# A change to a kernel

A Trainium2 kernel in raw Bass. Each change is traced through the code before it is run; then its result is given, and at the end why.

## The inputs

From the reference program:

~~~python
kernel_name = 'mk_gnn_resnorm_d2_gnn_r32_3a46ba'
~~~

The reference program's inputs, by name, type and shape:

~~~text
x: float32 [50000, 160]
src: int32 [25000]
dst: int32 [25000]
edge_attr_16: float32 [25000, 16]
edge_attr_4: float32 [25000, 4]
edge_attr_64: float32 [25000, 64]
node_vec1: float32 [50000, 1]
L0_gnn_lin1_ws: float32 [64, 64]
L0_gnn_lin1_wv: float32 [32, 32]
L0_gnn_fc_w1: float32 [64, 64]
L0_gnn_fc_w2: float32 [64, 224]
L0_gnn_sc_ws: float32 [64, 96]
L0_gnn_sc_wv: float32 [32, 32]
L0_gnn_lin2_ws: float32 [96, 96]
L0_gnn_lin2_wv: float32 [128, 32]
L1_gnn_Wfc1: float32 [16, 64]
L1_gnn_Wfc2: float32 [64, 192]
L1_gnn_Wsc0: float32 [64, 64]
L1_gnn_Wsc1: float32 [32, 32]
L1_gnn_Wl1_0: float32 [64, 64]
L1_gnn_Wl1_1: float32 [32, 32]
L1_gnn_Wl2_s: float32 [96, 64]
L1_gnn_Wl2_v: float32 [96, 32]
L1_gnn_Wa: float32 [96, 1]
~~~

## The kernel

This version passes the check below. Parts that the changes do not touch are left out, as marked.

~~~python
import math
import numpy as np
import concourse.bass as bass
from concourse import mybir
from contextlib import ExitStack
F32 = mybir.dt.float32
I32 = mybir.dt.int32
ALU = mybir.AluOpType
ACT = mybir.ActivationFunctionType
P = 128
N, E = 50000, 25000
S, V = 64, 32
D = S + 3 * V
M = S + 2 * V
PAIR = 2 * P
NP = -(-E // PAIR)
T = 4
GROUP = T * P
NG = -(-N // GROUP)
N_PAD = NG * GROUP
ROWS = N_PAD + PAIR
H = 64
EPS = 1e-5
WARM = [6, 6]
LAYERS = [
# ... lines 26 to 28 left out
def wait_count(eng, sem, n):
    if not isinstance(n, int) or n > 0:
        eng.wait_ge(sem, n)
def run_stages(eng, base, count, depth, stages):
    assert (count - depth) % 4 == 0
    for k in range(base, base + depth):
        for lag, f in stages:
            if k - lag >= base:
                f(k - lag, k - lag - base, (k - lag) % 4)
    with eng.Fori(base + depth, base + count - 3, 4) as i:
        for r in range(4):
            for lag, f in stages:
                f(i + (r - lag), i + (r - lag - base), (base + depth + r - lag) % 4)
    for k in range(base + count, base + count + depth):
        for lag, f in stages:
            if k - lag < base + count:
                f(k - lag, k - lag - base, (k - lag) % 4)
def landed(j, turn, ring, per=16):
    return (j - turn) * (per // ring) + per
def stored(n, turn):
    return 16 * len(range(turn, n, 4))
def program(nc, A, out):
    ctx = ExitStack()
    with ctx:
        def sb(name, shape, dt=F32):
            return ctx.enter_context(nc.sbuf_tensor(name, shape, dt))
        def two(name, shape, dt=F32):
            return [sb(f"{name}{u}", shape, dt) for u in range(2)] * 2
        def four(name, shape, dt=F32):
            return [sb(f"{name}{u}", shape, dt) for u in range(4)]
        def sem(name):
            return ctx.enter_context(nc.semaphore(name))
        def sem2(name):
            return [sem(f"{name}{u}") for u in range(2)] * 2
        def sem4(name):
            return [sem(f"{name}{u}") for u in range(4)]
        def dram(name, shape):
            return nc.dram_tensor(name, shape, F32, kind="Internal").ap()
        x1_rows = dram("x1_rows", (N_PAD, D))
        table = [dram(f"table{l}", (ROWS, LAYERS[l]["ROW"])) for l in range(2)]
        ident = sb("ident", [P, P])
# ... lines 70 to 79 left out
        earlier = sb("earlier", [P, PAIR])
        spare_row = sb("spare_row", [P, NP, 2])
        spare_i = sb("spare_i", [P, NP, 2], I32)
        minus_half = sb("minus_half", [P, T])
        quarter = sb("quarter", [P, T])
        dst_all = sb("dst_all", [P, NP * 2], I32)
        attr_all = sb("attr_all", [P, NP * 2, 6])
        ea_all = sb("ea_all", [P, NP * 2, 6])
# ... lines 88 to 111 left out
        is_later = two("is_later", [P, 2])
        step = two("step", [P, 2])
        junk = sb("junk", [P, 3 * P])
        xT = four("xT", [M, GROUP])
        zT = four("zT", [T * V, P])
        x1g = four("x1g", [P, T, D])
        x1z = two("x1z", [P, T, V])
        tab = four("tab", [P, T, 192])
        gate = two("gate", [P, T, 96])
        res = four("res", [P, T, D])
        stats = two("stats", [P, T, 6])
        mean2, apart, squares, apart2, var_in, var_e, neg_mean = [
            sb(n, [P, T]) for n in ("mean2", "apart", "squares", "apart2", "var_in", "var_e", "neg_mean")]
        rstd = four("rstd", [P, T])
        shift = four("shift", [P, T])
        y = four("y", [P, T, D])
        small = two("small", [P, T, 4])
        W1 = LAYERS[1]["ROW"]
        tab1 = [t_[:, :, :].rearrange("p t c -> p (t c)")[:, 0:T * W1].rearrange("p (t c) -> p t c", c=W1) for t_ in tab]
        ps = ctx.enter_context(nc.psum_tensor("ps", [P, 8 * 512], F32))
        def bank(b, n=512):
            return ps[:, b * 512:b * 512 + n]
        xgT_ps = bank(0, 384).rearrange("p (k e) -> p k e", k=3)
# ... lines 135 to 137 left out
        midT_ps = bank(4, 768).rearrange("p (k e) -> p k e", k=6)
        o_ps = [bank(6, 2 * (L["SO"] + 128)).rearrange("p (t c) -> p t c", t=2) for L in LAYERS]
        sum_ps = [bank(7, 2 * L["ROW"]).rearrange("p (t c) -> p t c", t=2) for L in LAYERS]
        n0_ps = [ps[:, u * 1024:(u + 1) * 1024].rearrange("p (b c) -> p b c", b=2)[:, :, 0:384]
                 .rearrange("p b (t c) -> p b t c", t=2) for u in range(2)]
        x0_ps = [bank(4 + 2 * u).rearrange("p (t c) -> p t c", t=T) for u in range(2)]
        z0_ps = [bank(5 + 2 * u, T * V).rearrange("p (t c) -> p t c", t=T) for u in range(2)]
        x1T_ps = [bank(2 * u) for u in range(2)]
        z1T_ps = [bank(2 * u + 1, P) for u in range(2)]
        n1_ps = [ps[:, (2 + u) * 1024:(3 + u) * 1024].rearrange("p (b c) -> p b c", b=2)[:, :, 0:2 * D]
                 .rearrange("p b (t c) -> p b t c", t=2) for u in range(2)]
        n0_ps, x0_ps, z0_ps, x1T_ps, z1T_ps, n1_ps = [b * 2 for b in (n0_ps, x0_ps, z0_ps, x1T_ps, z1T_ps, n1_ps)]
        s_w = sem("weights_loaded")
        s_all = sem("edge_arrays_loaded")
        s_fill = sem("weights_cleared")
# ... lines 153 to 193 left out
        s_nxT = sem4("turned_x_loaded")
        s_nx = sem4("node_inputs_loaded")
        s_z1 = sem("self_connection_added")
        s_nT = sem("nodes_turned")
        s_nTsb = sem("nodes_turned_copied")
        s_np = sem("self_connection_done")
        s_xb = sem("x_turned_back")
        s_added = sem("table_row_added")
        s_scgate = sem("gates_scaled")
        s_gate = sem("gates_ready")
        s_f = sem("gated_ready")
        s_res = sem("residual_ready")
        s_bn = sem("stats_ready")
        s_p1, s_p2, s_p3, s_p4 = [sem(f"variance_step{n}") for n in range(4)]
        s_rstd = sem("rstd_ready")
        s_shift = sem("shift_ready")
        s_y = sem("y_ready")
        s_store = sem4("y_stored")
        s_q1 = sem("count_step1")
        s_q2 = sem("count_step2")
        s_q3 = sem("count_step3")
# ... lines 215 to 217 left out
        for l, (w1, w2, l1s, l1v, scs, scv) in enumerate([
                ("L0_gnn_fc_w1", "L0_gnn_fc_w2", "L0_gnn_lin1_ws", "L0_gnn_lin1_wv", "L0_gnn_sc_ws", "L0_gnn_sc_wv"),
                ("L1_gnn_Wfc1", "L1_gnn_Wfc2", "L1_gnn_Wl1_0", "L1_gnn_Wl1_1", "L1_gnn_Wsc0", "L1_gnn_Wsc1")]):
            R = LAYERS[l]["R"]
# ... lines 222 to 224 left out
            SG = LAYERS[l]["SG"]
# ... lines 226 to 243 left out
        for l, w in ((0, wv), (1, wv1)):
            SO = LAYERS[l]["SO"]
# ... lines 246 to 258 left out
        for l in range(2):
            SG = LAYERS[l]["SG"]
# ... lines 261 to 267 left out
        def _(sp):
            sp.dma_start(dst_all[:, :], A["dst_col"]).then_inc(s_all, 16)
            sp.dma_start(attr_all[:, :, :].rearrange("p a b -> p (a b)"), A["attr6"]).then_inc(s_all, 16)
            sp.dma_start(a_all[:, :, :].rearrange("p g t -> p (g t)"), A["a_node"]).then_inc(s_all, 16)
            sp.wait_ge(s_fill, 1)
            for dst, src in loads:
                sp.dma_start(dst, src).then_inc(s_w, 16)
            for l in range(2):
                base = l * NP
                def load_src(j, m, u):
                    wait_count(sp, s_gather[u], landed(j - 4, u, 4, 32))
                    sp.dma_start(src_i[u][:, :], A["src_col"][bass.ds(m, 1)].rearrange("a p t -> p (a t)")).then_inc(s_src[u], 16)
                def load_attr(j, m, u):
                    wait_count(sp, s_hid, j - 3)
                    R2 = 2 * LAYERS[l]["R"]
                    sp.dma_start(attrT[u][0:R2, :], A[f"attrT{l}"][bass.ds(m, 1)].rearrange("a k e -> k (a e)")).then_inc(s_attr[u], 16)
                def load_dst_row(j, m, u):
                    wait_count(sp, s_same, j - 3)
                    sp.dma_start(dst_row[u][:, :], A["dst_row"][bass.ds(m, 1), :].partition_broadcast(P)).then_inc(s_drow[u], 16)
                def clear_table1(j, m, u):
                    sp.dma_start(table[1][bass.ds(m * GROUP, GROUP), :].rearrange("(p t) c -> p (t c)", t=T),
                                 zeros[:, 0:T * LAYERS[1]["ROW"]]).then_inc(s_zero[1], 16)
                assert NP == NG
                run_stages(sp, base, NP, 10, [(0, load_src), (0, load_attr), (4, load_dst_row)] + [(4, clear_table1)] * (l == 0))
                W = LAYERS[l]["ROW"]
                def load_turned(g, m, u):
                    wait_count(sp, s_xb, g - 3)
                    sp.dma_start(xT[u][:, :], A["xT"][bass.ds(m, 1)].rearrange("a k n -> k (a n)")).then_inc(s_nxT[u], 16)
                    sp.dma_start(zT[u][:, :], A["zT"][bass.ds(m, 1)].rearrange("a k n -> k (a n)")).then_inc(s_nxT[u], 16)
                def load_x1(g, m, u):
                    wait_count(sp, s_z1, g - 3 - NG)
                    sp.sem_inc(s_sptick, 1)
                    sp.dma_start(x1g[u][:, :, :].rearrange("p t c -> p (t c)"),
                                 x1_rows[bass.ds(m * GROUP, GROUP), :].rearrange("(p t) c -> p (t c)", t=T)).then_inc(s_nxT[u], 32)
                def load_table(g, m, u):
                    if isinstance(m, int) and m == 0:
                        for v in range(2):
                            sp.wait_ge(s_scat[v], (l + 1) * NP * 16)
                    wait_count(sp, s_res, g - 3)
                    sp.sem_inc(s_sptick, 1)
                    sp.dma_start(tab[u][:, :, :].rearrange("p t c -> p (t c)")[:, 0:T * W],
                                 table[l][bass.ds(m * GROUP, GROUP), :].rearrange("(p t) c -> p (t c)", t=T)).then_inc(s_nx[u], 16)
                if l == 0:
                    run_stages(sp, 0, NG, 10, [(0, load_turned), (2, load_table)])
                    sp.dma_start(table[1][N_PAD:ROWS, :].rearrange("(p t) c -> p (t c)", p=P),
                                 zeros[:, 0:2 * LAYERS[1]["ROW"]]).then_inc(s_zero[1], 16)
                else:
                    for u in range(4):
                        sp.wait_ge(s_store[u], stored(NG, u))
                    run_stages(sp, NG, NG, 10, [(0, load_x1), (2, load_table)])
            for u in range(4):
                sp.wait_ge(s_store[u], stored(2 * NG, u))
        @block.gpsimd
        def _(pool):
            nc.gpsimd.memset(ident[:, :], 0.0)
            nc.gpsimd.memset(earlier[:, :], 1.0)
            nc.gpsimd.memset(minus_half[:, :], -0.5)
            nc.gpsimd.memset(quarter[:, :], 0.25)
            nc.gpsimd.iota(spare_i[:, :, :], pattern=[[0, NP], [P, 2]], base=N_PAD, channel_multiplier=1).then_inc(s_step, 1)
            pool.wait_ge(s_step, 1)
            nc.gpsimd.affine_select(out=ident[:, :], in_=ident[:, :], compare_op=ALU.not_equal, fill=1.0,
                                    base=0, pattern=[[-1, P]], channel_multiplier=1)
# ... lines 330 to 332 left out
            for l in range(2):
                rows, width = (A["x_rows"], D + 1) if l == 0 else (x1_rows, D)
                def gather(j, m, u):
                    wait_count(pool, s_xgT, j - 3)
                    if l == 0:
                        wait_count(pool, s_ea, j - 3)
                    pool.wait_ge(s_src[u], landed(j, u, 4))
                    pool.sem_inc(s_ptick, 1)
                    for t in range(2):
                        pool.indirect_dma_start(
                            out=xg[u][:, t, 0:width], out_offset=None, in_=rows,
                            in_offset=bass.IndirectOffsetOnAxis(ap=src_i[u][:, t:t + 1], axis=0)).then_inc(s_gather[u], 16)
                def scatter(j, m, u):
                    wait_count(pool, s_sumsb, j + 1)
                    wait_count(pool, s_row, j + 1)
                    wait_count(pool, s_scat[(u + 1) % 2], landed(j - 1, (u + 1) % 2, 2, 32))
                    if isinstance(j, int) and j == l * NP:
                        pool.wait_ge(s_zero[l], 16 * (25 if l == 0 else NG + 1))
                    pool.sem_inc(s_ptick, 1)
                    W = LAYERS[l]["ROW"]
                    for t in range(2):
                        pool.indirect_dma_start(
                            out=table[l], out_offset=bass.IndirectOffsetOnAxis(ap=row_i[u][:, t:t + 1], axis=0),
                            in_=sums[u][:, t, 0:W], in_offset=None, compute_op=ALU.add).then_inc(s_scat[u], 16)
                if l == 1:
                    for u in range(4):
                        pool.wait_ge(s_store[u], stored(NG, u))
                run_stages(pool, l * NP, NP, 10, [(0, gather), (7, scatter)])
                def powers(g, m, u):
                    st = stats[u]
                    tt, ts = nc.gpsimd.tensor_tensor, nc.gpsimd.tensor_scalar
                    pool.wait_ge(s_bn, g + 1)
                    wait_count(pool, s_y, g - 3)
                    tt(mean2[:, :], st[:, :, 1], st[:, :, 4], ALU.add)
                    tt(apart[:, :], st[:, :, 1], st[:, :, 4], ALU.subtract)
                    tt(squares[:, :], st[:, :, 2], st[:, :, 5], ALU.add).then_inc(s_p1, 1)
                    pool.wait_ge(s_p1, g + 1)
                    tt(apart2[:, :], apart[:, :], apart[:, :], ALU.mult)
                    ts(neg_mean[:, :], mean2[:, :], -0.5, None, ALU.mult)
                    ts(var_in[:, :], squares[:, :], 1.0 / D, EPS, ALU.mult, ALU.add).then_inc(s_p2, 1)
                    pool.wait_ge(s_p2, g + 1)
                    tt(apart2[:, :], apart2[:, :], quarter[:, :], ALU.mult).then_inc(s_p3, 1)
                    pool.wait_ge(s_p3, g + 1)
                    tt(var_e[:, :], var_in[:, :], apart2[:, :], ALU.add).then_inc(s_p4, 1)
                    pool.wait_ge(s_p4, g + 1)
                    tt(rstd[u][:, :], var_e[:, :], minus_half[:, :], ALU.pow).then_inc(s_rstd, 1)
                    pool.wait_ge(s_rstd, g + 1)
                    tt(shift[u][:, :], neg_mean[:, :], rstd[u][:, :], ALU.mult).then_inc(s_shift, 1)
                def factor(g, m, u):
                    tt = nc.gpsimd.tensor_tensor
                    tb, q = tab1[u], small[u]
                    pool.wait_ge(s_q2, g + 1 - NG)
                    a_of = a_all[:, bass.ds(m, 1), :].rearrange("p g t -> p (g t)")
                    tt(q[:, :, 1], a_of, q[:, :, 1], ALU.mult).then_inc(s_q3, 1)
                    pool.wait_ge(s_q3, g + 1 - NG)
                    tt(q[:, :, 2], q[:, :, 1], tb[:, :, 0], ALU.mult).then_inc(s_q4, 1)
                    pool.wait_ge(s_q4, g + 1 - NG)
                    tt(q[:, :, 3], q[:, :, 2], q[:, :, 1], ALU.mult).then_inc(s_q5, 1)
                def scale_gates(g, m, u):
                    pool.wait_ge(s_gate, g + 1)
                    a = a_all[:, bass.ds(m, 1), :].rearrange("p g t -> p (g t)").unsqueeze(2).to_broadcast([P, T, 96])
                    nc.gpsimd.tensor_tensor(gate[u][:, :, :], gate[u][:, :, :], a, ALU.mult).then_inc(s_scgate, 1)
                if l == 0:
                    run_stages(pool, 0, NG, 10, [(0, scale_gates), (3, powers)])
                else:
                    run_stages(pool, NG, NG, 6, [(0, factor), (1, powers)])
        @block.tensor
        def _(pe):
            mm, turn = nc.tensor.matmul, nc.tensor.transpose
            pe.wait_ge(s_scaled, 1)
            pe.wait_ge(s_pconst, 1)
            for l in range(2):
                L = LAYERS[l]
                SO, R2 = L["SO"], 2 * L["R"]
                def turn_x(j, m, u):
                    pe.wait_ge(s_gather[u], landed(j, u, 4, 32))
                    pe.wait_ge(s_xz, j + 1)
                    wait_count(pe, s_xgTsb, j)
                    for t in range(2):
                        turn(xgT_ps[:, t, :], xg[u][:, t, 0:M], ident[:, :])
                    turn(xgT_ps[0:2 * V, 2, :], xz[u][:, :, :], ident[:, :]).then_inc(s_xgT, 1)
                def hidden(j, m, u):
                    pe.wait_ge(s_attr[u], landed(j, u, 4))
                    wait_count(pe, s_hidsb, j)
                    mm(hidT_ps, fc1[l][0:R2, :], attrT[u][0:R2, :], start=True, stop=True).then_inc(s_hid, 1)
                def first_map(j, m, u):
                    pe.wait_ge(s_xgTsb, j + 1)
                    wait_count(pe, s_hs, j)
                    pe.wait_ge(s_hidsb, j + 1)
                    for t in range(2):
                        mm(h_ps[:, t, 0:M], xgT[u][:, t, :], lin1_m[l][:, :], start=True, stop=True)
                    mm(h_ps[:, :, M:D], xgT[u][0:2 * V, 2, :], lin1_z[l][:, :], start=True, stop=True).then_inc(s_h, 1)
                def edge_weights(j, m, u):
                    wait_count(pe, s_mid, j)
                    for t in range(2):
                        q = slice(t * H, (t + 1) * H)
                        last = mm(w_ps[l][:, t, :], hidT[u][q, :], fc2[l][q, :], start=True, stop=True)
                    last.then_inc(s_wd, 1)
                def turn_mid(j, m, u):
                    pe.wait_ge(s_mid, j + 1)
                    wait_count(pe, s_midTsb, j)
                    for c in range(2):
                        for t in range(2):
                            last = turn(midT_ps[:, 2 * c + t, :], mid[u][:, t, c * P:(c + 1) * P], ident[:, :])
                    if L["cross"]:
                        for t in range(2):
                            last = turn(midT_ps[0:96, 4 + t, :], mid[u][:, t, 256:352], ident[:, :])
                    last.then_inc(s_midT, 1)
# ... lines 441 to 453 left out
                def sum_pair(j, m, u):
                    pe.wait_ge(s_ms, j + 1)
                    pe.wait_ge(s_mv, j + 1)
                    pe.wait_ge(s_same, j + 1)
                    wait_count(pe, s_sumsb, j)
                    mm(sum_ps[l][:, 0, :], same0[u][:, :], msg[l][u][:, 0, :], start=True, stop=False)
                    mm(sum_ps[l][:, 0, :], same1[u][:, 0:P], msg[l][u][:, 1, :], start=False, stop=True)
                    mm(sum_ps[l][:, 1, :], same1[u][:, P:PAIR], msg[l][u][:, 1, :], start=True, stop=True).then_inc(s_sum, 1)
                if l == 1:
                    pe.wait_ge(s_res, NG)
                run_stages(pe, l * NP, NP, 10, [(1, first_map), (0, hidden), (1, edge_weights), (0, turn_x),
                                                (3, second_map), (2, turn_mid), (5, sum_pair)])
                def self_connection(o, z, u, w_m, w_z):
                    for t in range(T):
                        mm(o[:, t // 2, t % 2, 0:z], xT[u][:, t * P:(t + 1) * P], w_m[:, :], start=True, stop=True)
                    for b in range(2):
                        last = mm(o[:, b, :, z:z + V], zT[u][:, :], w_z[:, b * 2 * V:(b + 1) * 2 * V], start=True, stop=True)
                    last.then_inc(s_np, 1)
                def nodes0(g, m, u):
                    pe.wait_ge(s_nxT[u], landed(g, u, 4, 32))
                    wait_count(pe, s_added, g - 1)
                    self_connection(n0_ps[u], 160, u, self_m[0], self_z[0])
                def turn_back(g, m, u):
                    wait_count(pe, s_res, g - 1)
                    for t in range(T):
                        turn(x0_ps[u][:, t, :], xT[u][:, t * P:(t + 1) * P], ident[:, :])
                    turn(z0_ps[u].rearrange("p t c -> p (t c)"), zT[u][:, :], ident[:, :]).then_inc(s_xb, 1)
                def turn1(g, m, u):
                    pe.wait_ge(s_nxT[u], landed(g, u, 4, 32))
                    pe.wait_ge(s_xz, g + 1 + 2 * NP - NG)
                    wait_count(pe, s_nTsb, g - 1 - NG)
                    for t in range(T):
                        turn(x1T_ps[u][:, t * P:(t + 1) * P], x1g[u][:, t, 0:M], ident[:, :])
                    turn(z1T_ps[u], x1z[u][:, :, :], ident[:, :]).then_inc(s_nT, 1)
                def nodes1(g, m, u):
                    pe.wait_ge(s_nTsb, g + 1 - NG)
                    wait_count(pe, s_z1, g - 1 - NG)
                    self_connection(n1_ps[u], M, u, self_m[1], self_z[1])
                pe.wait_ge(s_sumsb, (l + 1) * NP)
                for _ in range(WARM[l]):
                    mm(ps[:, 0:512], ident[:, :], zeros[:, 0:512], start=True, stop=True)
                if l == 0:
                    run_stages(pe, 0, NG, 6, [(0, nodes0), (1, turn_back)])
                else:
                    run_stages(pe, NG, NG, 6, [(0, turn1), (1, nodes1)])
        @block.scalar
        def _(act):
# ... lines 501 to 507 left out
            for l in range(2):
                L = LAYERS[l]
                SO, W = L["SO"], L["ROW"]
                def copy_h(j, m, u):
                    act.wait_ge(s_h, j + 1)
                    if not (isinstance(j, int) and j == (l + 1) * NP - 1):
                        act.wait_ge(s_hid, j + 2)
                    wait_count(act, s_mid, j - 1)
                    copy(hs[u][:, :, 0:D], h_ps[:, :, :])
                    copy(hs[u][:, :, D:D + 2 * V], h_ps[:, :, S:S + 2 * V]).then_inc(s_hs, 1)
                def hidden_act(j, m, u):
                    act.wait_ge(s_hid, j + 1)
                    wait_count(act, s_wd, j - 1)
                    nc.scalar.activation(hidT[u][:, :], hidT_ps, ACT.Silu).then_inc(s_hidsb, 1)
                def copy_z(j, m, u):
                    act.wait_ge(s_gather[u], landed(j, u, 4, 32))
                    wait_count(act, s_xgT, j - 1)
                    copy(xz[u][:, :, :], xg[u][:, :, M:D]).then_inc(s_xz, 1)
                def copy_xT(j, m, u):
                    act.wait_ge(s_xgT, j + 1)
                    wait_count(act, s_h, j - 1)
                    copy(xgT[u][:, 0:2, :], xgT_ps[:, 0:2, :])
                    copy(xgT[u][0:2 * V, 2, :], xgT_ps[0:2 * V, 2, :]).then_inc(s_xgTsb, 1)
                def copy_message(j, m, u):
                    act.wait_ge(s_o, j + 1)
                    wait_count(act, s_sum, j - 1)
                    copy(msg[l][u][:, :, 0:SO], o_ps[l][:, :, 0:SO]).then_inc(s_ms, 1)
                def copy_midT(j, m, u):
                    act.wait_ge(s_midT, j + 1)
                    wait_count(act, s_o, j - 1)
                    last = copy(midT[u][:, 0:4, :], midT_ps[:, 0:4, :])
                    if L["cross"]:
                        last = copy(midT[u][0:96, 4:6, :], midT_ps[0:96, 4:6, :])
                    last.then_inc(s_midTsb, 1)
                def copy_sums(j, m, u):
                    act.wait_ge(s_sum, j + 1)
                    wait_count(act, s_scat[u], landed(j - 2, u % 2, 2, 32))
                    copy(sums[u][:, :, 0:W], sum_ps[l][:, :, :]).then_inc(s_sumsb, 1)
                run_stages(act, l * NP, NP, 10, [(0, copy_z), (1, copy_h), (0, hidden_act), (0, copy_xT),
                                                 (3, copy_message), (2, copy_midT), (5, copy_sums)])
                def gates(g, m, u):
                    act.wait_ge(s_added, g + 1)
                    wait_count(act, s_f, g - 1)
                    for t in range(T):
                        a = a_all[:, bass.ds(m, 1), t:t + 1].rearrange("p g t -> p (g t)")
                        last = nc.scalar.activation(gate[u][:, t, :], tab[u][:, t, 0:96], ACT.Sigmoid, scale=a)
                    last.then_inc(s_gate, 1)
                def copy_z1(g, m, u):
                    act.wait_ge(s_nxT[u], landed(g, u, 4, 32))
                    wait_count(act, s_nT, g - 1 - NG)
                    copy(x1z[u][:, :, :], x1g[u][:, :, M:D]).then_inc(s_xz, 1)
                def copy_nT(g, m, u):
                    act.wait_ge(s_nT, g + 1 - NG)
                    wait_count(act, s_np, g - 1)
                    copy(xT[u][:, :], x1T_ps[u])
                    copy(zT[u][:, :], z1T_ps[u]).then_inc(s_nTsb, 1)
                def normalise(g, m, u):
                    act.wait_ge(s_shift, g + 1)
                    wait_count(act, s_store[u], landed(g - 4, u, 4))
                    for t in range(T):
                        last = nc.scalar.activation(y[u][:, t, :], res[u][:, t, :], ACT.Identity,
                                                    scale=rstd[u][:, t:t + 1], bias=shift[u][:, t:t + 1])
                    last.then_inc(s_y, 1)
                def store(g, m, u):
                    act.wait_ge(s_y, g + 1)
                    act.sem_inc(s_atick, 1)
                    to = x1_rows if l == 0 else out
                    act.dma_start(to[bass.ds(m * GROUP, GROUP), :].rearrange("(p t) c -> p (t c)", t=T),
                                  y[u][:, :, :].rearrange("p t c -> p (t c)")).then_inc(s_store[u], 16)
                run_stages(act, l * NG, NG, 10, ([(0, gates)] if l == 0 else [(0, copy_z1), (1, copy_nT)]) + [(5, store), (4, normalise)])
        @block.vector
        def _(dve):
# ... lines 580 to 596 left out
            def planes(ap):
                return ap.rearrange("p t (i c) -> p t i c", c=V)
            for l in range(2):
                L = LAYERS[l]
                SO = L["SO"]
                def scale_attr(j, m, u):
                    dve.wait_ge(s_gather[u], landed(j, u, 4, 32))
                    at = bass.ds(m * 2, 2)
                    a = xg[u][:, :, D:D + 1].to_broadcast([P, 2, 6])
                    tt(ea_all[:, at, :], attr_all[:, at, :], a, ALU.mult).then_inc(s_ea, 1)
# ... lines 607 to 613 left out
                    def comp(k):
                        return ea_all[:, bass.ds(m * 2, 2), k:k + 3].unsqueeze(3).to_broadcast([P, 2, 3, V])
                    def e0(t):
                        return ea_all[:, bass.ds(m * 2 + t, 1), 0:1].rearrange("p a b -> p (a b)")
# ... lines 618 to 642 left out
                def message_vectors(j, m, u):
                    dve.wait_ge(s_ms, j + 1)
                    wait_count(dve, s_sum, j - 1)
                    e1 = ea_all[:, bass.ds(m * 2, 2), 1:4].unsqueeze(3).to_broadcast([P, 2, 3, V])
                    p32 = o_ps[l][:, :, SO + 3 * V:SO + 4 * V].unsqueeze(2).to_broadcast([P, 2, 3, V])
                    tt(planes(pe1[u][:, :, :]), p32, e1, ALU.mult).then_inc(s_pe1, 1)
                def message_sum(j, m, u):
                    dve.wait_ge(s_pe1, j + 1)
                    tt(msg[l][u][:, :, SO:SO + 3 * V], pe1[u][:, :, :], o_ps[l][:, :, SO:SO + 3 * V], ALU.add).then_inc(s_mv, 1)
                def compare(j, m, u):
                    dve.wait_ge(s_drow[u], landed(j, u, 4))
                    wait_count(dve, s_sum, j - 1)
                    def dst(t):
                        return dst_f[:, bass.ds(m * 2 + t, 1)]
                    nc.vector.tensor_scalar(same0[u][:, :], dst_row[u][:, 0:P], dst(0), None, ALU.is_equal)
                    nc.vector.tensor_scalar(same1[u][:, :], dst_row[u][:, :], dst(1), None, ALU.is_equal).then_inc(s_same, 1)
                def mark_later(j, m, u):
                    dve.wait_ge(s_same, j + 1)
                    dve.sem_inc(s_dtick, 1)
                    ttr = nc.vector.tensor_tensor_reduce
                    ttr(out=junk[:, 0:P], in0=same0[u][:, :], in1=earlier[:, P:PAIR], scale=1.0, scalar=0.0,
                        op0=ALU.mult, op1=ALU.max, accum_out=is_later[u][:, 0:1])
                    ttr(out=junk[:, P:], in0=same1[u][:, :], in1=earlier[:, :], scale=1.0, scalar=0.0,
                        op0=ALU.mult, op1=ALU.max, accum_out=is_later[u][:, 1:2]).then_inc(s_later, 1)
                def step_rows(j, m, u):
                    dve.wait_ge(s_later, j + 1)
                    tt(step[u][:, :], is_later[u][:, :], to_spare[:, bass.ds(m * 2, 2)], ALU.mult).then_inc(s_stepd, 1)
                def choose_rows(j, m, u):
                    wait_count(dve, s_scat[u], landed(j - 2, u % 2, 2, 32))
                    at = bass.ds(m * 2, 2)
                    if l == 0:
                        dve.wait_ge(s_stepd, j + 1)
                        tt(row_i[u][:, :], step[u][:, :], dst_f[:, at], ALU.add)
                        tt(row_all[:, at], step[u][:, :], dst_f[:, at], ALU.add).then_inc(s_row, 1)
                    else:
                        nc.vector.tensor_copy(row_i[u][:, :], row_all[:, at]).then_inc(s_row, 1)
# ... lines 679 to 682 left out
                else:
                    run_stages(dve, NP, NP, 10, [
                        (4, message_vectors), (4, compare), (4, message_sum), (1, products), (5, choose_rows)])
                def add_table(g, m, u):
                    dve.wait_ge(s_np, g + 1)
                    dve.wait_ge(s_nx[u], landed(g, u, 4))
                    t4 = tab[u][:, :, :].rearrange("p (b t) c -> p b t c", b=2)
                    tt(t4, n0_ps[u], t4, ALU.add).then_inc(s_added, 1)
                def gated0(g, m, u):
                    dve.wait_ge(s_scgate, g + 1)
                    wait_count(dve, s_y, g - 3)
                    tt(res[u][:, :, 0:S], tab[u][:, :, 0:S], gate[u][:, :, 0:S], ALU.mult)
                    tt(planes(res[u][:, :, S:D]), planes(tab[u][:, :, 96:192]),
                       gate[u][:, :, S:96].unsqueeze(2).to_broadcast([P, T, 3, V]), ALU.mult).then_inc(s_f, 1)
                def residual0(g, m, u):
                    dve.wait_ge(s_f, g + 1)
                    dve.wait_ge(s_xb, g + 1)
                    tt(res[u][:, :, 0:M], res[u][:, :, 0:M], x0_ps[u], ALU.add)
                    tt(res[u][:, :, M:D], res[u][:, :, M:D], z0_ps[u], ALU.add).then_inc(s_res, 1)
                def residual1(g, m, u):
                    tb, q = tab1[u], small[u]
                    dve.wait_ge(s_nx[u], landed(g, u, 4))
                    wait_count(dve, s_res, g - 1)
                    nc.vector.tensor_scalar(q[:, :, 0], tb[:, :, 161], 1.0, None, ALU.max).then_inc(s_q1, 1)
                    dve.wait_ge(s_np, g + 1)
                    wait_count(dve, s_y, g - 3)
                    def self_connection(t):
                        a = a_all[:, bass.ds(m, 1), t:t + 1].rearrange("p g t -> p (g t)")
                        return stt(res[u][:, t, :], n1_ps[u][:, t // 2, t % 2, :], a, x1g[u][:, t, :], ALU.mult, ALU.add)
                    self_connection(0)
                    dve.wait_ge(s_q1, g + 1 - NG)
                    nc.vector.reciprocal(q[:, :, 1], q[:, :, 0]).then_inc(s_q2, 1)
                    for t in range(1, T):
                        last = self_connection(t)
                    last.then_inc(s_z1, 1)
                def table_row1(g, m, u):
                    dve.wait_ge(s_z1, g + 1 - NG)
                    dve.wait_ge(s_q5, g + 1 - NG)
                    for t in range(T):
                        last = stt(res[u][:, t, :], tab1[u][:, t, 1:161], small[u][:, t, 3:4], res[u][:, t, :], ALU.mult, ALU.add)
                    last.then_inc(s_res, 1)
                def stats_of(g, m, u):
                    dve.wait_ge(s_res, g + 1)
                    wait_count(dve, s_shift, g - 1)
                    for t in range(T):
                        last = nc.vector.bn_stats(stats[u][:, t, :], res[u][:, t, :])
                    last.then_inc(s_bn, 1)
                if l == 0:
                    run_stages(dve, 0, NG, 6, [(2, gated0), (0, add_table), (2, residual0), (3, stats_of)])
                else:
                    run_stages(dve, NG, NG, 6, [(0, residual1), (1, stats_of), (0, table_row1)])
_WEIGHTS = [
# ... lines 735 to 737 left out
def kernel(**inputs):
# ... lines 739 to 745 left out
    turned = padded.reshape(NG, P, T, D).transpose(0, 3, 2, 1).reshape(NG, D, GROUP)
    a_node = np.zeros(N_PAD, a.dtype)
    a_node[:N] = a[:, 0]
    def edges(v, fill=0):
        p = np.full((NP * PAIR,) + v.shape[1:], fill, v.dtype)
        p[:E] = v
        return p.reshape((NP, 2, P) + v.shape[1:])
    src, dst = edges(g["src"]), edges(g["dst"], N)
    attr = edges(g["edge_attr_4"])[..., [0, 1, 2, 3, 1, 2]]
    arrays = {
        "x_rows": np.concatenate([planar, a], 1),
        "xT": turned[:, :M], "zT": turned[:, M:].reshape(NG, V, T, P).transpose(0, 2, 1, 3).reshape(NG, T * V, P),
        "a_node": a_node.reshape(NG, P, T).transpose(1, 0, 2).reshape(P, NG * T),
        "src_col": src.transpose(0, 2, 1),
        "dst_col": dst.transpose(2, 0, 1).reshape(P, NP * 2),
# ... lines 761 to 768 left out
    aps = {k[3:]: nc.dram_tensor(k, v.shape, mybir.dt.from_np(v.dtype), kind="ExternalInput").ap()
           for k, v in arrays.items()}
    out = nc.dram_tensor("out_rows", (N_PAD, D), F32, kind="ExternalOutput").ap()
# ... lines 772 to 776 left out
~~~

## The check

Each version is built for the chip and then run in the instruction-level simulator with its race detector on. The run must end, and the outputs must be finite and agree with the reference within bounds. A version can fail by a data race, a semaphore race, a deadlock, NaN or inf, wrong values, a read of memory that it has not written, or a refusal by the build. The simulator fills memory that was never written with NaN and refuses most reads of bytes that still belong to an earlier tile.

## Change 1, to the kernel above

~~~diff
--- before.py
+++ after.py
@@ -80,8 +80,7 @@
         earlier = sb("earlier", [P, PAIR])
         spare_row = sb("spare_row", [P, NP, 2])
         spare_i = sb("spare_i", [P, NP, 2], I32)
-        minus_half = sb("minus_half", [P, T])
-        quarter = sb("quarter", [P, T])
+        minus_half = sb("minus_half", [P, 2 * T])
         dst_all = sb("dst_all", [P, NP * 2], I32)
         attr_all = sb("attr_all", [P, NP * 2, 6])
         ea_all = sb("ea_all", [P, NP * 2, 6])
@@ -112,18 +111,22 @@
         is_later = two("is_later", [P, 2])
         step = two("step", [P, 2])
         junk = sb("junk", [P, 3 * P])
-        xT = four("xT", [M, GROUP])
-        zT = four("zT", [T * V, P])
+        xzT = four("xzT", [P, GROUP + P])
+        xT = [w[0:M, 0:GROUP] for w in xzT]
+        zT = [w[0:T * V, GROUP:GROUP + P] for w in xzT]
         x1g = four("x1g", [P, T, D])
         x1z = two("x1z", [P, T, V])
         tab = four("tab", [P, T, 192])
         gate = two("gate", [P, T, 96])
         res = four("res", [P, T, D])
-        stats = two("stats", [P, T, 6])
-        mean2, apart, squares, apart2, var_in, var_e, neg_mean = [
-            sb(n, [P, T]) for n in ("mean2", "apart", "squares", "apart2", "var_in", "var_e", "neg_mean")]
-        rstd = four("rstd", [P, T])
-        shift = four("shift", [P, T])
+        stats2 = [sb(f"stats{h}", [P, 2, T, 6]) for h in range(2)]
+        stats = [stats2[u // 2][:, u % 2, :, :] for u in range(4)]
+        mean2, apart, squares, apart2, var_in, var4, neg_mean2, half_rstd = [
+            sb(n, [P, 2 * T]) for n in ("mean2", "apart", "squares", "apart2", "var_in", "var4", "neg_mean2", "half_rstd")]
+        rstd2 = [sb(f"rstd{h}", [P, 2 * T]) for h in range(2)]
+        shift2 = [sb(f"shift{h}", [P, 2 * T]) for h in range(2)]
+        rstd = [rstd2[u // 2][:, u % 2 * T:(u % 2 + 1) * T] for u in range(4)]
+        shift = [shift2[u // 2][:, u % 2 * T:(u % 2 + 1) * T] for u in range(4)]
         y = four("y", [P, T, D])
         small = two("small", [P, T, 4])
         W1 = LAYERS[1]["ROW"]
@@ -138,15 +141,13 @@
         midT_ps = bank(4, 768).rearrange("p (k e) -> p k e", k=6)
         o_ps = [bank(6, 2 * (L["SO"] + 128)).rearrange("p (t c) -> p t c", t=2) for L in LAYERS]
         sum_ps = [bank(7, 2 * L["ROW"]).rearrange("p (t c) -> p t c", t=2) for L in LAYERS]
-        n0_ps = [ps[:, u * 1024:(u + 1) * 1024].rearrange("p (b c) -> p b c", b=2)[:, :, 0:384]
-                 .rearrange("p b (t c) -> p b t c", t=2) for u in range(2)]
-        x0_ps = [bank(4 + 2 * u).rearrange("p (t c) -> p t c", t=T) for u in range(2)]
-        z0_ps = [bank(5 + 2 * u, T * V).rearrange("p (t c) -> p t c", t=T) for u in range(2)]
-        x1T_ps = [bank(2 * u) for u in range(2)]
-        z1T_ps = [bank(2 * u + 1, P) for u in range(2)]
-        n1_ps = [ps[:, (2 + u) * 1024:(3 + u) * 1024].rearrange("p (b c) -> p b c", b=2)[:, :, 0:2 * D]
-                 .rearrange("p b (t c) -> p b t c", t=2) for u in range(2)]
-        n0_ps, x0_ps, z0_ps, x1T_ps, z1T_ps, n1_ps = [b * 2 for b in (n0_ps, x0_ps, z0_ps, x1T_ps, z1T_ps, n1_ps)]
+        def rows_of(b, n):
+            return ps[:, b * 512:(b + 2) * 512].rearrange("p (t c) -> p t c", t=T)[:, :, 0:n]
+        n0_ps = [rows_of(2 * u, 192) for u in range(2)] * 2
+        x0_ps = [rows_of(4 + 2 * u, D) for u in range(2)] * 2
+        x1T_ps = [bank(2 * u) for u in range(2)] * 2
+        z1T_ps = [bank(2 * u + 1, P) for u in range(2)] * 2
+        n1_ps = [rows_of(4 + 2 * u, D) for u in range(2)] * 2
         s_w = sem("weights_loaded")
         s_all = sem("edge_arrays_loaded")
         s_fill = sem("weights_cleared")
@@ -198,16 +199,17 @@
         s_nTsb = sem("nodes_turned_copied")
         s_np = sem("self_connection_done")
         s_xb = sem("x_turned_back")
-        s_added = sem("table_row_added")
         s_scgate = sem("gates_scaled")
         s_gate = sem("gates_ready")
         s_f = sem("gated_ready")
         s_res = sem("residual_ready")
         s_bn = sem("stats_ready")
-        s_p1, s_p2, s_p3, s_p4 = [sem(f"variance_step{n}") for n in range(4)]
+        s_p1, s_p2, s_p3 = [sem(f"variance_step{n}") for n in range(3)]
         s_rstd = sem("rstd_ready")
         s_shift = sem("shift_ready")
         s_y = sem("y_ready")
+        s_y3 = sem("last_tile_of_y_ready")
+        s_ntick = sem("pool_waited_for_nodes")
         s_store = sem4("y_stored")
         s_q1 = sem("count_step1")
         s_q2 = sem("count_step2")
@@ -292,8 +294,7 @@
                 W = LAYERS[l]["ROW"]
                 def load_turned(g, m, u):
                     wait_count(sp, s_xb, g - 3)
-                    sp.dma_start(xT[u][:, :], A["xT"][bass.ds(m, 1)].rearrange("a k n -> k (a n)")).then_inc(s_nxT[u], 16)
-                    sp.dma_start(zT[u][:, :], A["zT"][bass.ds(m, 1)].rearrange("a k n -> k (a n)")).then_inc(s_nxT[u], 16)
+                    sp.dma_start(xzT[u][:, :], A["xzT"][bass.ds(m, 1)].rearrange("a k n -> k (a n)")).then_inc(s_nxT[u], 32)
                 def load_x1(g, m, u):
                     wait_count(sp, s_z1, g - 3 - NG)
                     sp.sem_inc(s_sptick, 1)
@@ -303,7 +304,7 @@
                     if isinstance(m, int) and m == 0:
                         for v in range(2):
                             sp.wait_ge(s_scat[v], (l + 1) * NP * 16)
-                    wait_count(sp, s_res, g - 3)
+                    wait_count(sp, s_res if l else s_np, g - 3)
                     sp.sem_inc(s_sptick, 1)
                     sp.dma_start(tab[u][:, :, :].rearrange("p t c -> p (t c)")[:, 0:T * W],
                                  table[l][bass.ds(m * GROUP, GROUP), :].rearrange("(p t) c -> p (t c)", t=T)).then_inc(s_nx[u], 16)
@@ -322,7 +323,6 @@
             nc.gpsimd.memset(ident[:, :], 0.0)
             nc.gpsimd.memset(earlier[:, :], 1.0)
             nc.gpsimd.memset(minus_half[:, :], -0.5)
-            nc.gpsimd.memset(quarter[:, :], 0.25)
             nc.gpsimd.iota(spare_i[:, :, :], pattern=[[0, NP], [P, 2]], base=N_PAD, channel_multiplier=1).then_inc(s_step, 1)
             pool.wait_ge(s_step, 1)
             nc.gpsimd.affine_select(out=ident[:, :], in_=ident[:, :], compare_op=ALU.not_equal, fill=1.0,
@@ -359,25 +359,33 @@
                         pool.wait_ge(s_store[u], stored(NG, u))
                 run_stages(pool, l * NP, NP, 10, [(0, gather), (7, scatter)])
                 def powers(g, m, u):
-                    st = stats[u]
+                    if u % 2 == 0:
+                        return
+                    h = u // 2
+                    st = stats2[h][:, :, :, :].rearrange("p g t s -> p (g t) s")
                     tt, ts = nc.gpsimd.tensor_tensor, nc.gpsimd.tensor_scalar
                     pool.wait_ge(s_bn, g + 1)
                     wait_count(pool, s_y, g - 3)
-                    tt(mean2[:, :], st[:, :, 1], st[:, :, 4], ALU.add)
                     tt(apart[:, :], st[:, :, 1], st[:, :, 4], ALU.subtract)
-                    tt(squares[:, :], st[:, :, 2], st[:, :, 5], ALU.add).then_inc(s_p1, 1)
+                    tt(squares[:, :], st[:, :, 2], st[:, :, 5], ALU.add)
+                    tt(mean2[:, :], st[:, :, 1], st[:, :, 4], ALU.add).then_inc(s_p1, 2)
                     pool.wait_ge(s_p1, g + 1)
                     tt(apart2[:, :], apart[:, :], apart[:, :], ALU.mult)
-                    ts(neg_mean[:, :], mean2[:, :], -0.5, None, ALU.mult)
-                    ts(var_in[:, :], squares[:, :], 1.0 / D, EPS, ALU.mult, ALU.add).then_inc(s_p2, 1)
+                    ts(var_in[:, :], squares[:, :], 4.0 / D, 4.0 * EPS, ALU.mult, ALU.add).then_inc(s_p2, 2)
+                    ts(neg_mean2[:, :], mean2[:, :], -1.0, None, ALU.mult)
                     pool.wait_ge(s_p2, g + 1)
-                    tt(apart2[:, :], apart2[:, :], quarter[:, :], ALU.mult).then_inc(s_p3, 1)
+                    tt(var4[:, :], var_in[:, :], apart2[:, :], ALU.add).then_inc(s_p3, 2)
                     pool.wait_ge(s_p3, g + 1)
-                    tt(var_e[:, :], var_in[:, :], apart2[:, :], ALU.add).then_inc(s_p4, 1)
-                    pool.wait_ge(s_p4, g + 1)
-                    tt(rstd[u][:, :], var_e[:, :], minus_half[:, :], ALU.pow).then_inc(s_rstd, 1)
+                    tt(half_rstd[:, :], var4[:, :], minus_half[:, :], ALU.pow).then_inc(s_rstd, 2)
                     pool.wait_ge(s_rstd, g + 1)
-                    tt(shift[u][:, :], neg_mean[:, :], rstd[u][:, :], ALU.mult).then_inc(s_shift, 1)
+                    tt(shift2[h][:, :], neg_mean2[:, :], half_rstd[:, :], ALU.mult)
+                    ts(rstd2[h][:, :], half_rstd[:, :], 2.0, None, ALU.mult).then_inc(s_shift, 2)
+                def normalise_last(g, m, u):
+                    pool.wait_ge(s_shift, g + 1)
+                    wait_count(pool, s_store[u], landed(g - 4, u, 4))
+                    pool.sem_inc(s_ntick, 1)
+                    nc.gpsimd.tensor_scalar(y[u][:, T - 1, :], res[u][:, T - 1, :], rstd[u][:, T - 1:T], shift[u][:, T - 1:T],
+                                            ALU.mult, ALU.add).then_inc(s_y3, 1)
                 def factor(g, m, u):
                     tt = nc.gpsimd.tensor_tensor
                     tb, q = tab1[u], small[u]
@@ -393,9 +401,9 @@
                     a = a_all[:, bass.ds(m, 1), :].rearrange("p g t -> p (g t)").unsqueeze(2).to_broadcast([P, T, 96])
                     nc.gpsimd.tensor_tensor(gate[u][:, :, :], gate[u][:, :, :], a, ALU.mult).then_inc(s_scgate, 1)
                 if l == 0:
-                    run_stages(pool, 0, NG, 10, [(0, scale_gates), (3, powers)])
+                    run_stages(pool, 0, NG, 10, [(0, scale_gates), (3, powers), (4, normalise_last)])
                 else:
-                    run_stages(pool, NG, NG, 6, [(0, factor), (1, powers)])
+                    run_stages(pool, NG, NG, 6, [(0, factor), (1, powers), (2, normalise_last)])
         @block.tensor
         def _(pe):
             mm, turn = nc.tensor.matmul, nc.tensor.transpose
@@ -463,21 +471,28 @@
                     pe.wait_ge(s_res, NG)
                 run_stages(pe, l * NP, NP, 10, [(1, first_map), (0, hidden), (1, edge_weights), (0, turn_x),
                                                 (3, second_map), (2, turn_mid), (5, sum_pair)])
-                def self_connection(o, z, u, w_m, w_z):
-                    for t in range(T):
-                        mm(o[:, t // 2, t % 2, 0:z], xT[u][:, t * P:(t + 1) * P], w_m[:, :], start=True, stop=True)
-                    for b in range(2):
-                        last = mm(o[:, b, :, z:z + V], zT[u][:, :], w_z[:, b * 2 * V:(b + 1) * 2 * V], start=True, stop=True)
-                    last.then_inc(s_np, 1)
                 def nodes0(g, m, u):
                     pe.wait_ge(s_nxT[u], landed(g, u, 4, 32))
-                    wait_count(pe, s_added, g - 1)
-                    self_connection(n0_ps[u], 160, u, self_m[0], self_z[0])
+                    wait_count(pe, s_f, g - 1)
+                    o = n0_ps[u]
+                    for t in range(T):
+                        mm(o[:, t, 0:160], xT[u][:, t * P:(t + 1) * P], self_m[0][:, :], start=t % 2 == 0, stop=False,
+                           skip_group_check=True)
+                    for b in range(2):
+                        mm(o[:, 2 * b:2 * b + 2, 160:192], zT[u][:, :], self_z[0][:, b * 2 * V:(b + 1) * 2 * V],
+                           start=False, stop=False, skip_group_check=True)
+                    pe.wait_ge(s_nx[u], landed(g, u, 4))
+                    for t in range(T):
+                        last = mm(o[:, t, :], ident[:, :], tab[u][:, t, :], start=False, stop=True, skip_group_check=True)
+                    last.then_inc(s_np, 1)
                 def turn_back(g, m, u):
                     wait_count(pe, s_res, g - 1)
                     for t in range(T):
-                        turn(x0_ps[u][:, t, :], xT[u][:, t * P:(t + 1) * P], ident[:, :])
-                    turn(z0_ps[u].rearrange("p t c -> p (t c)"), zT[u][:, :], ident[:, :]).then_inc(s_xb, 1)
+                        turn(x0_ps[u][:, t, 0:M], xT[u][:, t * P:(t + 1) * P], ident[:, :])
+                    for b in range(2):
+                        q = slice(b * 2 * V, (b + 1) * 2 * V)
+                        last = turn(x0_ps[u][:, 2 * b:2 * b + 2, M:D], zT[u][q, :], ident[q, q])
+                    last.then_inc(s_xb, 1)
                 def turn1(g, m, u):
                     pe.wait_ge(s_nxT[u], landed(g, u, 4, 32))
                     pe.wait_ge(s_xz, g + 1 + 2 * NP - NG)
@@ -488,12 +503,18 @@
                 def nodes1(g, m, u):
                     pe.wait_ge(s_nTsb, g + 1 - NG)
                     wait_count(pe, s_z1, g - 1 - NG)
-                    self_connection(n1_ps[u], M, u, self_m[1], self_z[1])
+                    o = n1_ps[u]
+                    for t in range(T):
+                        mm(o[:, t, 0:M], xT[u][:, t * P:(t + 1) * P], self_m[1][:, :], start=True, stop=True)
+                    for b in range(2):
+                        last = mm(o[:, 2 * b:2 * b + 2, M:D], zT[u][:, :], self_z[1][:, b * 2 * V:(b + 1) * 2 * V],
+                                  start=True, stop=True)
+                    last.then_inc(s_np, 1)
                 pe.wait_ge(s_sumsb, (l + 1) * NP)
                 for _ in range(WARM[l]):
                     mm(ps[:, 0:512], ident[:, :], zeros[:, 0:512], start=True, stop=True)
                 if l == 0:
-                    run_stages(pe, 0, NG, 6, [(0, nodes0), (1, turn_back)])
+                    run_stages(pe, 0, NG, 6, [(1, turn_back), (0, nodes0)])
                 else:
                     run_stages(pe, NG, NG, 6, [(0, turn1), (1, nodes1)])
         @block.scalar
@@ -546,11 +567,11 @@
                 run_stages(act, l * NP, NP, 10, [(0, copy_z), (1, copy_h), (0, hidden_act), (0, copy_xT),
                                                  (3, copy_message), (2, copy_midT), (5, copy_sums)])
                 def gates(g, m, u):
-                    act.wait_ge(s_added, g + 1)
+                    act.wait_ge(s_np, g + 1)
                     wait_count(act, s_f, g - 1)
                     for t in range(T):
                         a = a_all[:, bass.ds(m, 1), t:t + 1].rearrange("p g t -> p (g t)")
-                        last = nc.scalar.activation(gate[u][:, t, :], tab[u][:, t, 0:96], ACT.Sigmoid, scale=a)
+                        last = nc.scalar.activation(gate[u][:, t, :], n0_ps[u][:, t, 0:96], ACT.Sigmoid, scale=a)
                     last.then_inc(s_gate, 1)
                 def copy_z1(g, m, u):
                     act.wait_ge(s_nxT[u], landed(g, u, 4, 32))
@@ -564,12 +585,13 @@
                 def normalise(g, m, u):
                     act.wait_ge(s_shift, g + 1)
                     wait_count(act, s_store[u], landed(g - 4, u, 4))
-                    for t in range(T):
+                    for t in range(T - 1):
                         last = nc.scalar.activation(y[u][:, t, :], res[u][:, t, :], ACT.Identity,
                                                     scale=rstd[u][:, t:t + 1], bias=shift[u][:, t:t + 1])
                     last.then_inc(s_y, 1)
                 def store(g, m, u):
                     act.wait_ge(s_y, g + 1)
+                    act.wait_ge(s_y3, g + 1)
                     act.sem_inc(s_atick, 1)
                     to = x1_rows if l == 0 else out
                     act.dma_start(to[bass.ds(m * GROUP, GROUP), :].rearrange("(p t) c -> p (t c)", t=T),
@@ -683,22 +705,17 @@
                 else:
                     run_stages(dve, NP, NP, 10, [
                         (4, message_vectors), (4, compare), (4, message_sum), (1, products), (5, choose_rows)])
-                def add_table(g, m, u):
-                    dve.wait_ge(s_np, g + 1)
-                    dve.wait_ge(s_nx[u], landed(g, u, 4))
-                    t4 = tab[u][:, :, :].rearrange("p (b t) c -> p b t c", b=2)
-                    tt(t4, n0_ps[u], t4, ALU.add).then_inc(s_added, 1)
                 def gated0(g, m, u):
                     dve.wait_ge(s_scgate, g + 1)
                     wait_count(dve, s_y, g - 3)
-                    tt(res[u][:, :, 0:S], tab[u][:, :, 0:S], gate[u][:, :, 0:S], ALU.mult)
-                    tt(planes(res[u][:, :, S:D]), planes(tab[u][:, :, 96:192]),
+                    wait_count(dve, s_y3, g - 3)
+                    tt(res[u][:, :, 0:S], n0_ps[u][:, :, 0:S], gate[u][:, :, 0:S], ALU.mult)
+                    tt(planes(res[u][:, :, S:D]), planes(n0_ps[u][:, :, 96:192]),
                        gate[u][:, :, S:96].unsqueeze(2).to_broadcast([P, T, 3, V]), ALU.mult).then_inc(s_f, 1)
                 def residual0(g, m, u):
                     dve.wait_ge(s_f, g + 1)
                     dve.wait_ge(s_xb, g + 1)
-                    tt(res[u][:, :, 0:M], res[u][:, :, 0:M], x0_ps[u], ALU.add)
-                    tt(res[u][:, :, M:D], res[u][:, :, M:D], z0_ps[u], ALU.add).then_inc(s_res, 1)
+                    tt(res[u][:, :, :], res[u][:, :, :], x0_ps[u], ALU.add).then_inc(s_res, 1)
                 def residual1(g, m, u):
                     tb, q = tab1[u], small[u]
                     dve.wait_ge(s_nx[u], landed(g, u, 4))
@@ -706,9 +723,10 @@
                     nc.vector.tensor_scalar(q[:, :, 0], tb[:, :, 161], 1.0, None, ALU.max).then_inc(s_q1, 1)
                     dve.wait_ge(s_np, g + 1)
                     wait_count(dve, s_y, g - 3)
+                    wait_count(dve, s_y3, g - 3)
                     def self_connection(t):
                         a = a_all[:, bass.ds(m, 1), t:t + 1].rearrange("p g t -> p (g t)")
-                        return stt(res[u][:, t, :], n1_ps[u][:, t // 2, t % 2, :], a, x1g[u][:, t, :], ALU.mult, ALU.add)
+                        return stt(res[u][:, t, :], n1_ps[u][:, t, :], a, x1g[u][:, t, :], ALU.mult, ALU.add)
                     self_connection(0)
                     dve.wait_ge(s_q1, g + 1 - NG)
                     nc.vector.reciprocal(q[:, :, 1], q[:, :, 0]).then_inc(s_q2, 1)
@@ -723,12 +741,12 @@
                     last.then_inc(s_res, 1)
                 def stats_of(g, m, u):
                     dve.wait_ge(s_res, g + 1)
-                    wait_count(dve, s_shift, g - 1)
+                    wait_count(dve, s_shift, g - 2 - u % 2)
                     for t in range(T):
                         last = nc.vector.bn_stats(stats[u][:, t, :], res[u][:, t, :])
                     last.then_inc(s_bn, 1)
                 if l == 0:
-                    run_stages(dve, 0, NG, 6, [(2, gated0), (0, add_table), (2, residual0), (3, stats_of)])
+                    run_stages(dve, 0, NG, 6, [(1, gated0), (2, stats_of), (1, residual0)])
                 else:
                     run_stages(dve, NG, NG, 6, [(0, residual1), (1, stats_of), (0, table_row1)])
 _WEIGHTS = [
@@ -754,7 +772,7 @@
     attr = edges(g["edge_attr_4"])[..., [0, 1, 2, 3, 1, 2]]
     arrays = {
         "x_rows": np.concatenate([planar, a], 1),
-        "xT": turned[:, :M], "zT": turned[:, M:].reshape(NG, V, T, P).transpose(0, 2, 1, 3).reshape(NG, T * V, P),
+        "xzT": np.concatenate([turned[:, :M], turned[:, M:].reshape(NG, V, T, P).transpose(0, 2, 1, 3).reshape(NG, T * V, P)], 2),
         "a_node": a_node.reshape(NG, P, T).transpose(1, 0, 2).reshape(P, NG * T),
         "src_col": src.transpose(0, 2, 1),
         "dst_col": dst.transpose(2, 0, 1).reshape(P, NP * 2),
~~~

### Trace

1. The hunks in order.
- Constants: `minus_half` widens to `[P, 2 * T]`; `quarter` goes.
- SBUF: `xT`/`zT` become slices of `xzT [P, 640]`; `stats`, `rstd`, `shift` become slices of paired buffers.
- PSUM: `rows_of` gives 256-column rows over two banks. `n0_ps` uses banks 0-3; `x0_ps` and `n1_ps` use 4-7.
- Semaphores: `s_added` and one `s_p` go; `s_y3` and `s_ntick` come.
- SP: one xzT load with +32; the layer-0 table load waits on `s_np`.
- Pool: `powers` per pair, plus `normalise_last`.
- PE: the table row is added by an identity matmul; z is turned back in halves; the stage order is swapped.
- ACT: `gates` reads PSUM, `normalise` does three tiles, `store` waits on `s_y3`.
- DVE: `add_table` goes, `gated0` reads PSUM, the `stats_of` wait and the stages change.
- Host: an `xzT` array.

2. Sizes. NG = NP = 98, and 98-10 and 98-6 divide by 4. The host concatenates (98,128,512) with (98,128,128) into (98,128,640), which fills `xzT[u]`. Offsets 0:512 and 512:640 match the two views. SBUF grows by well under 1 KiB.

3. Does `start=t % 2 == 0` lose or stale-add anything in `nodes0`? Rows t=0,1 lie in bank 2u and t=2,3 in bank 2u+1. The t=0 matmul clears bank 2u's bits and sets columns 0:160. The t=1 matmul, without start, finds clear bits at 256:416 and overwrites. The z matmul writes 160:192 and 416:448, still clear. The identity matmul then covers 192 columns per row with bits set, so it adds. This follows the Trainium skill's PSUM page: a matmul without `first_mm` overwrites where the bit is clear and adds where it is set, with the clear covering the whole bank. WARM leaves bits in bank 0, which t=0 clears. Outputs span all quadrants, so no partial quadrant arises.

4. Is `tab` readable there? `pe.wait_ge(s_nx[u], landed(g, u, 4))` precedes the identity matmuls. Layer-0 width is 192, as the old 4×192 addition required, so no column stays unloaded. Its only layer-0 reader is now PE, and `s_np >= g-3` means tile g-4 was consumed. At g=98, `s_res >= 95` implies tile 94 passed `gated0`, hence `s_np`.

5. Who guards n0 reuse? Tile g takes the slot of g-2. `s_f >= g-1` means `gated0(g-2)` finished; it waited for `s_scgate`, which waited for `s_gate`, so ACT's read is also over. ACT and DVE read the same bank only in that order. Neighbouring tiles use different banks.

6. `turn_back`: z halves q=0:64 and 64:128 with `ident[q, q]` produce [128, 64], stored as [128,2,32] at row columns 128:160. The zT partition is t*32+v, so half b gives rows 2b and 2b+1. Operands start at 0 and 64, legal row positions. Could the two row tiles collide in one bank? b=0 writes bank 4+2u and b=1 bank 5+2u, so they do not. The three-dimensional output with a 256 step is new for `turn`; 3-D inputs already occur, and the z matmuls write 3-D outputs. Nothing printed forbids it. Later starts clear bits only, and nothing accumulates here. `residual0` and `gated0` each have a single PSUM input.

7. Could the added PE wait on `s_nx` deadlock with SP? SP step k runs `load_turned(k)`, then `load_table(k-2)`. `load_turned(k)` needs `turn_back(k-4)`, at PE step k-3, now ahead of `nodes0(k-3)`. Before it comes `nodes0(k-4)`, needing `load_table(k-4)`, issued at SP step k-2. The chain descends. xzT reuse is covered by `s_xb >= g-3`, since `nodes0(g-4)` precedes that turn in PE's order and matmuls complete in program order.

8. Pair arithmetic. var4 = 4·squares/D + 4·EPS + apart², which is 4(var+EPS). Its -0.5 power is rstd/2; doubled it is rstd. Shift is -mean2 times half, which equals -mean·rstd. Correct. Writers in `powers`: `s_p1` sits on the last of three; `s_p2` follows apart2 and var_in. `neg_mean2` has no increment of its own, but `half_rstd` is a later instruction and its completion is awaited before the shift. Each Q7 core handles its partitions in sequence and completion joins all eight, so the later count covers it. The same argument covers shift2 before `s_shift`.

9. Counts. For g=1 the pair adds 2 and the wait is 2; for g=97 it is 98. Layer 1 starts at 98, u=2, so pairs stay (98,99). `stats_of` slots: g=4 needs `s_shift >= 2`, g=5 also 2, both meaning pair (0,1); g=98 needs 96, meaning pair (94,95). These match the buffer reuse.

10. Does `normalise_last` on the even tile run before its pair? Layer 0: `powers(1)` is at step 4 and precedes `normalise_last(0)`, also at step 4. Layer 1: `powers(99)` and `normalise_last(98)` share a step, powers first. The last pair (194,195) closes in the drain. Its res inputs are covered by the pool's `s_bn` wait. y[3] reuse waits on `s_store[u]`: at g=98 the count is (94-2)·4+16=384, equal to `stored(98, 2)`. All operands are SBUF, which GpSimd requires.

11. rstd2/shift2 reuse: `powers(g)` waits for `s_y >= g-3`, covering ACT; the pool's own earlier reads lie before `s_p` waits of an intermediate `powers`. res reuse waits on both `s_y` and `s_y3`, in both layers. `store` waits on both. ACT writes rows 0-2 and Pool row 3, disjoint bytes.

12. Cycle through the pairing? In layer 0, ACT step k `normalise(k-4)` for even k needs `powers(k-3)` at pool step k, behind `scale_gates(k)`, which needs `gates(k)`, issued earlier in the same ACT step. That needs `gated0(k-2)`, which needs y of k-6, made at step k-2. In layer 1, `residual1(k)` needs y(k-4), from `powers` at pool step k-2 or earlier, behind `factor(k-2)`, fed by `residual1(k-2)`. Both chains go backwards and end at the prologue.

13. Other lines: `nodes1` writes rows separately with start and no accumulation. `pe.wait_ge(s_res, NG)` still covers all PSUM readers before layer 1's edge work. Parts of `kernel` and `products` are unseen. Removed `add_table` waits (`s_np`, `s_nx`) now live in `gates` and `nodes0`.

14. Weighing: no fault was found. The riskiest access is the un-started accumulation into n0, closed by `start=t % 2 == 0` per bank; the remaining doubt is the builder's view of the strided transpose output. A pass is forecast.

Verdict before the run: it passes the check (chance of passing: 82 in 100).

### Result

The version passed the check. It also gave the right result on a Trainium2 chip.

## Why change 1 passed

A near version deadlocked:

~~~text
DeadlockException: Deadlock detected!
simulate(): machine quiescent with 32 timeline(s) still parked — deadlock:
  Core 0: PL waits for an instruction of its own.
  The program has branches, so an instruction said to be still to come may never run.
  Core 0: PL is stuck at I-1093 (EventSemaphore, just before kernel.py:387): shift_ready (Sem180) is 0 and must be >= 1. PL I-110
~~~

From that version to this one:

~~~diff
--- before.py
+++ after.py
@@ -402,7 +402,7 @@
                     nc.gpsimd.tensor_tensor(gate[u][:, :, :], gate[u][:, :, :], a, ALU.mult).then_inc(s_scgate, 1)
                 if l == 0:
-                    run_stages(pool, 0, NG, 10, [(0, scale_gates), (4, normalise_last), (3, powers)])
+                    run_stages(pool, 0, NG, 10, [(0, scale_gates), (3, powers), (4, normalise_last)])
                 else:
-                    run_stages(pool, NG, NG, 6, [(0, factor), (2, normalise_last), (1, powers)])
+                    run_stages(pool, NG, NG, 6, [(0, factor), (1, powers), (2, normalise_last)])
         @block.tensor
         def _(pe):
~~~

The change makes `powers` work on pairs: it returns at once for even `u` and, for odd `u`, adds 2 to `shift_ready`. So tile 0's scale and shift exist only once `powers(1)` has run. In layer 0, `powers` has lag 3 and `normalise_last` lag 4, so both `powers(1)` and `normalise_last(0)` fall in Pool's step 4. Pool runs its own stream in program order, so the list order inside a step decides. `[(0, scale_gates), (3, powers), (4, normalise_last)]` puts the increment ahead of `pool.wait_ge(s_shift, g + 1)`.

The near version lists `normalise_last` first. At step 4 Pool then waits for `shift_ready` >= 1 while the only increments come from its own later `powers(1)`. The message says this: "PL waits for an instruction of its own", `shift_ready` "is 0 and must be >= 1". The rule comes from the code and the message. Layer 1's list has the same order, with `powers(99)` and `normalise_last(98)` sharing a step.

The other new risk, accumulating the table row in PSUM, holds because `start=t % 2 == 0` clears each of the two banks once; later matmuls there overwrite clear columns, and the identity matmul adds. That clearing rule is the Trainium skill's PSUM page.

The trace in hindsight. The forecast was right. Step 10 decided it: it found `powers(1)` and `normalise_last(0)` in one Pool step, with `powers` listed first, which is the order the near version reverses. Step 14 instead named the PSUM accumulation as riskiest; that access is sound by step 3.

Step 11 is true where it says "the pool's own earlier reads lie before `s_p` waits of an intermediate `powers`". In layer 0, `normalise_last(1)` runs at step 5 and the next odd call, `powers(3)`, at step 6, and its `s_p` waits are met by `powers(3)`'s own later instructions, whose completion joins all eight cores and so covers the earlier read, as in step 8. Buffer reuse by `powers(5)` is also covered by the chain through `s_bn`: `stats_of(5)` follows `gated0(5)`, which waits for `s_y3` >= 2.

The pass settles step 14's doubt about the strided transpose output. Step 13 names some of the unseen lines.

To carry over. When a stage is changed to produce results for two tiles at once, check on the same engine's queue that the producing call for the later tile is listed before the consumer of the earlier tile whenever their lags put both in one step.
